# A change to a kernel

A Trainium2 kernel in raw Bass. Each change is traced through the code before it is run; then its result is given, and at the end why.

## The inputs

From the reference program:

~~~python
kernel_name = 'mk_flamingo_gated_d1_seqx_r2_9a48d0'
~~~

The reference program's inputs, by name, type and shape:

~~~text
x: float32 [16, 224, 512]
ctx_1024: float32 [16, 750, 512]
g_xattn: float32 [1]
g_ffn: float32 [1]
L0_ffn_gate_w: float32 [512, 8]
L0_ffn_w1: float32 [8, 512, 256]
L0_ffn_w2: float32 [8, 256, 512]
L0_ffn_w3: float32 [8, 512, 256]
~~~

## The kernel

This version passes the check below. Parts that the changes do not touch are left out, as marked.

~~~python
import concourse.bass as bass
from concourse import mybir
from contextlib import ExitStack
import numpy as np
F32 = mybir.dt.float32
F16 = mybir.dt.float16
I32 = mybir.dt.int32
U32 = mybir.dt.uint32
ALU = mybir.AluOpType
ACT = mybir.ActivationFunctionType
AX = mybir.AxisListType
B, S, D = 16, 224, 512
C = 750
E, HID, TOPK = 8, 256, 2
T = B * S
EPS = 1e-5
X_BITS = 10
TOP = 15
BIAS, MANT = 127, 23
HID_BITS = TOP - 2 * ((D - 1).bit_length() + TOP)
PARTS = ((0, 0), (0, 1), (1, 0))
A_BITS = -(D.bit_length() // 2)
ROOT = (BIAS + 1) // 2
P = 128
TT = S // 2
CR, NC = 125, 6
NQ = NC // 2
CS = CR + 1
KD = D // P
KH = HID // P
EB = T // P
TRASH = E * EB
NB = (T * TOPK) // P + E - 1
PEEL = 3
AHEAD = 2
NBM = NB + AHEAD
RING = 6
assert (NB - AHEAD - 1) % RING == 0
def hold(eng, sem, value):
    eng.wait_ge(sem, value)
    eng.nop(nofuse=True)
def later(i, n):
    return not isinstance(i, int) or i >= n
class Seq:
    def __init__(self, eng, sem, base=0):
        self.eng, self.sem, self.base, self.n = eng, sem, base, 0
    def done(self, ins):
        self.n += 1
        return ins.then_inc(self.sem, 1)
    def hold(self):
        hold(self.eng, self.sem, self.base + self.n)
    def settle(self):
        self.eng.wait_ge(self.sem, self.base + self.n)
def build(nc, x, ctx, g_xattn, g_ffn, gate_w, w1, w2, w3, out):
    xf_dram = nc.dram_tensor("xf_rows", (T + P, D), F32).ap()
    table = nc.dram_tensor("route_table", ((TRASH + 1) * P, 2), I32).ap()
    st = ExitStack()
    with st:
        def sb(name, shape, dt=F32):
            return st.enter_context(nc.sbuf_tensor(name, shape, dt))
        def ps(name, shape, dt=F32):
            return st.enter_context(nc.psum_tensor(name, shape, dt))
        def sem(name):
            return st.enter_context(nc.semaphore(name))
        w13 = sb("w13", [P, E * KD * 2 * 2 * HID], F16)
        w2s = sb("w2s", [P, E * KH * 2 * D], F16)
        w_raw = sb("w_raw", [P, KD * HID])
        w_sum = sb("w_sum", [P, 1])
        w_gsum = sb("w_gsum", [P, 1])
        w_exp = sb("w_exp", [P, 1], I32)
        w_expf = sb("w_expf", [P, 1])
        w_s = sb("w_s", [P, 1], I32)
        w_inv = sb("w_inv", [P, 3, E], I32)
        w1_s = sb("w1_s", [P, E])
        q_tmp = sb("q_tmp", [P, 2, E])
        Q = sb("Q", [P, E * 3])
        cols = [sb(f"cols{u}", [P, 3]) for u in range(2)]
        gate = sb("gate", [P, KD, E])
# ... lines 79 to 88 left out
        g_tanh = sb("g_tanh", [P, 2])
        ctx_raw = sb("ctx_raw", [P, NC, D])
        ctx_part = [[sb(f"ctx_part{u}{h}", [CR, NC, D], F16) for h in range(2)] for u in range(2)]
        ctxT_buf = [sb(f"ctxT{u}", [P, 2 * KD * NC * CS], F16) for u in range(2)]
        ctxT = [b[:, :].rearrange("p (g c) -> p g c", g=2 * KD) for b in ctxT_buf]
        ctx_sum = sb("ctx_sum", [P, 1])
        ctx_gsum = sb("ctx_gsum", [P, 1])
        ctx_exp = sb("ctx_exp", [P, 1], I32)
        ctx_expf = sb("ctx_expf", [P, 1])
        ctx_s = [sb(f"ctx_s{u}", [P, 1], I32) for u in range(2)]
        ctx_inv = sb("ctx_inv", [P, 1], I32)
        a_s = [sb(f"a_s{u}", [P, 1]) for u in range(2)]
        h_s = [sb(f"h_s{u}", [P, 1]) for u in range(2)]
        o_s = [sb(f"o_s{u}", [P, 1]) for u in range(2)]
        x_sb = [sb(f"x{u}", [TT, 2, D]) for u in range(2)]
        xn = sb("xn", [TT, 2, D])
        xnT = [sb(f"xnT{u}", [P, 2, KD, S], F16) for u in range(2)]
# ... lines 106 to 111 left out
        mv1 = sb("mv1", [TT, 2, 2])
# ... lines 113 to 120 left out
        M = sb("M", [TT, 2, E])
        R = sb("R", [TT, 2, E])
# ... lines 123 to 128 left out
        pos_f = sb("pos_f", [TT, 2 * TOPK])
        pos_i = [sb(f"pos_i{u}", [TT, 2 * TOPK], I32) for u in range(2)]
        route = [sb(f"route{u}", [TT, 2, TOPK, 2], I32) for u in range(2)]
        cnt_i = sb("cnt_i", [1, E], I32)
        nblk = sb("nblk", [1, E])
        first = sb("first", [1, E + 1])
        gap = sb("gap", [1, E])
        bidx = sb("bidx", [1, NBM])
        m_e = sb("m_e", [1, NBM])
        m_r = sb("m_r", [1, NBM])
        m_t = sb("m_t", [1, NBM])
        bmap = sb("bmap", [1, 2, NBM], I32)
        meta = [sb(f"meta{n}", [P, 2], I32) for n in range(RING)]
        score = [meta[n][:, 1:2].bitcast(F32) for n in range(RING)]
        words = [b[:, :].bitcast(I32) for b in ctxT_buf]
        init_i = words[1][:, 0:TRASH + 1]
# ... lines 145 to 159 left out
        dve_seq = sem("dve_seq")
        tanh_ready = sem("tanh_ready")
        table_ready = sem("table_ready")
        x_loaded = [sem(f"x_loaded{u}") for u in range(2)]
        ctx_loaded = [sem(f"ctx_loaded{q}") for q in range(NQ)]
        ctx_sum_ready, ctx_gsum_ready, ctx_scaled = (sem(n) for n in ("ctx_sum_ready", "ctx_gsum_ready", "ctx_scaled"))
        ctx_high, ctx_split = sem("ctx_high"), sem("ctx_split")
        a_high, a_split, xn_high = sem("a_high"), sem("a_split"), sem("xn_high")
        w_loaded, w_sum_ready, w_gsum_ready, w_scaled = (sem(n) for n in ("w_loaded", "w_sum_ready", "w_gsum_ready", "w_scaled"))
        w_high, w_split, q_ready, cols_ready = (sem(n) for n in ("w_high", "w_split", "q_ready", "cols_ready"))
        ctxT_made, ctxT_ready = sem("ctxT_made"), sem("ctxT_ready")
        h_made, a_ready, attn_part = sem("h_made"), sem("a_ready"), sem("attn_part")
        xn_ready = sem("xn_ready")
        small_made, small_ready = sem("small_made"), sem("small_ready")
        x2_ready, xf_ready = sem("x2_ready"), sem("xf_ready")
        mv1_ready, mv2_ready, rstd1_ready, rstd2_ready = (sem(n) for n in ("mv1_ready", "mv2_ready", "rstd1_ready", "rstd2_ready"))
# ... lines 176 to 188 left out
        hhT_made, hhT_ready = sem("hhT_made"), sem("hhT_ready")
        y_made, y_ready = sem("y_made"), sem("y_ready")
        added = sem("added")
        def batches(eng, body, seq=None, steps=0):
            for i in range(PEEL):
                body(i, i % 2, i // 2)
            pairs = (B - 1 - PEEL) // 2
            with eng.Fori(0, pairs) as it:
                if seq:
                    total, seq.base, seq.n = seq.base + seq.n, it * steps + (seq.base + seq.n), 0
                body(it * 2 + PEEL, PEEL % 2, it + PEEL // 2)
                body(it * 2 + (PEEL + 1), (PEEL + 1) % 2, it + (PEEL + 1) // 2)
                if seq:
                    assert seq.n == steps, seq.n
            if seq:
                seq.base, seq.n = total + pairs * steps, 0
            body(B - 1, (B - 1) % 2, (B - 1) // 2)
        def weight_at(kind, e, part):
            if kind == 2:
                return w2s[:, bass.ds(e * (KH * 2 * D), KH * 2 * D)].rearrange("p (k h n) -> p k h n", k=KH, h=2)[:, :, part, :]
            return w13[:, bass.ds(e * (KD * 4 * HID), KD * 4 * HID)].rearrange("p (k h n) -> p k h n", k=KD, h=2)[:, :, part, kind * HID:(kind + 1) * HID]
        def first_matrix(body, i, u, h):
            if not later(i, 1):
                body(0, 2, E - 1)
            elif u:
                body(h * 3 + 1, 0, h)
            else:
                body(h * 3, 2, h - 1)
        def second_matrix(body, i, u, h):
            if u:
                body(h * 3 + 2, 1, h)
# ... lines 220 to 227 left out
        def _(sp):
            def load_x(i, u):
                sp.dma_start(x_sb[u][:, :, :], x[bass.ds(i * S, S), :].rearrange("(t p) d -> p t d", p=TT)).then_inc(x_loaded[u], 16)
            def load_ctx(i, q):
                sp.dma_start(ctx_raw[0:CR, 2 * q:2 * q + 2, :],
                             ctx[bass.ds(i * C + 2 * q * CR, 2 * CR), :].rearrange("(c p) d -> p c d", p=CR)).then_inc(ctx_loaded[q], 16)
# ... lines 234 to 256 left out
            def store_norm(j):
                sp.wait_ge(xf_ready, j * 2 + 2)
                sp.dma_start(xf_dram[bass.ds(j * S, S), :].rearrange("(t p) d -> p t d", p=TT), xf[:, :, :]).then_inc(xf_stored, 16)
            def step(i, u, h, load_two=True):
                last = isinstance(i, int) and i == B - 1
                if later(i, 1):
                    store_rows(i - 1)
                    if not last:
                        load_x(i + 1, 1 - u)
                    store_norm(i - 1)
                if load_two:
                    for q in range(NQ - 1):
                        sp.wait_ge(ctx_split, i * NQ + (NQ + q + 1))
                        load_ctx(i + 2, q)
                second_matrix(load_weight, i, u, h)
                if load_two:
                    sp.wait_ge(ctx_split, i * NQ + 2 * NQ)
                    load_ctx(i + 2, NQ - 1)
                if not last:
                    first_matrix(load_weight, i + 1, 1 - u, h + u)
            for i in range(PEEL):
                step(i, i % 2, i // 2)
# ... lines 279 to 305 left out
        def _(pool):
# ... lines 307 to 326 left out
            seq.done(g.tensor_copy(ident16[:, :], ident[:, :]))
            def inv_std(mv, at, ready, out_ready, n):
                hold(pool, ready, n)
                seq.done(g.tensor_scalar(ve[:, at:at + 2], mv[:, :, 1], EPS, None, ALU.add))
                seq.hold()
                g.tensor_tensor(rstd[:, at:at + 2], ve[:, at:at + 2], neg_half[:, at:at + 2], ALU.pow).then_inc(out_ready, 1)
            def max_over_partitions(dst, src, ready, out_ready, n):
                hold(pool, ready, n)
                g.partition_all_reduce(dst, src, P, bass.bass_isa.ReduceOp.max).then_inc(out_ready, 1)
            def weight_sum(n, kind, e):
                max_over_partitions(w_gsum[:, :], w_sum[:, :], w_sum_ready, w_gsum_ready, n + 1)
            def exps(j):
                hold(pool, dl_ready, j + 1)
                g.tensor_tensor(ex[:, :, :].rearrange("p t e -> p (t e)"), euler[:, :], dl[:, :, :].rearrange("p t e -> p (t e)"), ALU.pow).then_inc(ex_ready, 1)
            def send_routes(j, v):
                hold(pool, route_ready, j + 1)
                for t in range(2):
                    for k in range(TOPK):
                        m = t * TOPK + k
                        g.indirect_dma_start(out=table, out_offset=bass.IndirectOffsetOnAxis(ap=pos_i[v][:, m:m + 1], axis=0),
                                             in_=route[v][:, t, k, :], in_offset=None).then_inc(routed[v], 16)
            max_over_partitions(ctx_gsum[:, :], ctx_sum[:, :], ctx_sum_ready, ctx_gsum_ready, 1)
            inv_std(mv1, 0, mv1_ready, rstd1_ready, 1)
            pool.wait_ge(table_ready, 48)
            def step(i, u, h):
                last = isinstance(i, int) and i == B - 1
                if not last:
                    max_over_partitions(ctx_gsum[:, :], ctx_sum[:, :], ctx_sum_ready, ctx_gsum_ready, i + 2)
                if later(i, 1):
                    inv_std(mv2, 2, mv2_ready, rstd2_ready, i)
                first_matrix(weight_sum, i, u, h)
                if later(i, 2):
                    exps(i - 2)
                if not last:
                    inv_std(mv1, 0, mv1_ready, rstd1_ready, i + 2)
                second_matrix(weight_sum, i, u, h)
                if later(i, 2):
                    send_routes(i - 2, u)
            batches(pool, step, seq, 4)
            inv_std(mv2, 2, mv2_ready, rstd2_ready, B)
            for j in (B - 2, B - 1):
                exps(j)
                send_routes(j, j % 2)
            pool.wait_ge(phase2, 1)
            for v in range(2):
                pool.wait_ge(routed[v], 16 * 2 * TOPK * B // 2)
# ... lines 373 to 391 left out
            for u in range(2):
                pool.wait_ge(gathered[u], 16 * ((NBM + 1 - u) // 2))
            pool.wait_ge(added, 16 * NB)
        @block.scalar
        def _(act):
            a = nc.scalar
            act.wait_ge(small_loaded, 48)
            a.activation(g_tanh[:, :], g_raw[:, :], ACT.Tanh).then_inc(tanh_ready, 1)
            def ctx_squares(i, u):
                for q in range(NQ):
                    hold(act, ctx_loaded[q], i * 16 + 16)
                if later(i, 2):
                    hold(act, attn_part, i * NQ - NQ)
                a.activation(ctx_part[u][0][:, :, :], ctx_raw[0:CR, :, :], ACT.Square, accum_out=ctx_sum[0:CR, :]).then_inc(ctx_sum_ready, 1)
            def weight_squares(n, kind, e):
                hold(act, w_loaded, n * 16 + 16)
                a.activation(weight_at(kind, e, 0), w_raw[:, :].rearrange("p (k n) -> p k n", k=(KD, KD, KH)[kind]), ACT.Square,
                             accum_out=w_sum[:, :]).then_inc(w_sum_ready, 1)
            def ctx_high_part(i, u, q):
                if q == 0:
                    hold(act, ctx_scaled, i + 1)
                    hold(act, ctx_sum_ready, i + 1)
                c = slice(2 * q, 2 * q + 2)
                a.activation(ctx_part[u][0][:, c, :], ctx_raw[0:CR, c, :], ACT.Copy, scale=ctx_s[u][0:CR, :].bitcast(F32)).then_inc(ctx_high, 1)
            def ctxT_out(i, u, c):
                act.wait_ge(ctxT_made, i * NC + c + 1)
                a.activation(ctxT[u][:, :, c * CS:c * CS + CR], T_half[c % 2], ACT.Copy).then_inc(ctxT_ready, 1)
            def gelu(i, u, q):
                n, m = i * NQ + q, (u + q) % 2
                act.wait_ge(h_made, n + 1)
                if later(i, 1) or q == 2:
                    act.wait_ge(a_split, n - 1)
                a.activation(a_f[m][:, :], H_ps[m][0:CR, 0:2 * S], ACT.Gelu_apprx_tanh, scale=h_s[u][0:CR, :]).then_inc(a_ready, 1)
                act.wait_ge(a_ready, n + 1)
                if later(i, 1):
                    act.wait_ge(attn_part, n + 1 - NQ)
                a.activation(a_part[0][:, 2 * q:2 * q + 2, :].rearrange("p c s -> p (c s)"), a_f[m][:, :], ACT.Copy, scale=a_s[u][0:CR, :]).then_inc(a_high, 1)
            def xfT_out(idx, t):
                act.wait_ge(small_made, idx + 1)
                a.activation(xfT[:, t, :, :], X_ps[:, 0:KD * TT].rearrange("p (k r) -> p k r", k=KD), ACT.Copy).then_inc(small_ready, 1)
            def xnT_high(idx, u, t):
                act.wait_ge(small_made, idx + 1)
                a.activation(xnT[u][:, 0, :, t * TT:(t + 1) * TT], X_ps[:, 0:KD * TT].rearrange("p (k r) -> p k r", k=KD), ACT.Copy, scale=2.0 ** X_BITS).then_inc(xn_high, 1)
            def weight_high(n, kind, e):
                hold(act, w_scaled, n + 1)
                hold(act, w_sum_ready, n + 1)
                a.activation(weight_at(kind, e, 0), w_raw[:, :].rearrange("p (k n) -> p k n", k=(KD, KD, KH)[kind]), ACT.Copy, scale=w_s[:, :].bitcast(F32)).then_inc(w_high, 1)
            act.wait_ge(pool_seq, POOL_START)
            ctx_squares(0, 0)
            for q in range(NQ):
                ctx_high_part(0, 0, q)
            for c in range(NC):
                ctxT_out(0, 0, c)
            for t in range(2):
                xnT_high(t, 0, t)
            act.wait_ge(table_ready, 48)
            def step(i, u, h):
                last = isinstance(i, int) and i == B - 1
                if not last:
                    ctx_squares(i + 1, 1 - u)
                first_matrix(weight_squares, i, u, h)
                gelu(i, u, 0)
                gelu(i, u, 1)
                if not last:
                    ctx_high_part(i + 1, 1 - u, 0)
                gelu(i, u, 2)
                if not last:
                    ctx_high_part(i + 1, 1 - u, 1)
                if later(i, 1):
                    for t in range(2):
                        xfT_out(i * 4 + t, t)
                first_matrix(weight_high, i, u, h)
                if not last:
                    for c in range(2):
                        ctxT_out(i + 1, 1 - u, c)
                    ctx_high_part(i + 1, 1 - u, 2)
                    for t in range(2):
                        xnT_high(i * 4 + 2 + t, 1 - u, t)
                second_matrix(weight_squares, i, u, h)
                if not last:
                    for c in range(2, NC):
                        ctxT_out(i + 1, 1 - u, c)
                second_matrix(weight_high, i, u, h)
            batches(act, step)
            for t in range(2):
                xfT_out((B - 1) * 4 + 2 + t, t)
            def rows_high(b, u):
                act.wait_ge(xgT_made, b + 1)
                a.activation(xgT[u][0], T_ps[u][:, :], ACT.Copy, scale=2.0 ** X_BITS).then_inc(xgT_high, 1)
            def hid_high(b):
                act.wait_ge(hhT_made, b + 1)
# ... lines 483 to 505 left out
        def _(dve):
# ... lines 507 to 512 left out
            def norm_stats(src, mv, ready):
# ... lines 514 to 516 left out
                for t in range(2):
                    last = v.bn_aggr(mv[:, t, :], stats[:, t, :])
                    if t == 0:
                        seq.done(last)
                last.then_inc(ready, 1)
            def scale_from(gmax, exp, expf, inv, s):
                seq.done(v.tensor_scalar(exp, gmax.bitcast(I32), MANT + 1, None, ALU.logical_shift_right))
                seq.settle()
                seq.done(v.tensor_scalar(expf, exp, float(ROOT), float(1 << MANT), ALU.add, ALU.mult))
                seq.settle()
                seq.done(v.tensor_scalar(inv, expf, float((TOP - 1) << MANT), None, ALU.subtract))
                return v.tensor_scalar(s, expf, -1.0, float((2 * BIAS + TOP - 1) << MANT), ALU.mult, ALU.add)
            def context_scale(i, u):
                dve.wait_ge(ctx_gsum_ready, i + 1)
                seq.done(scale_from(ctx_gsum[:, :], ctx_exp[:, :], ctx_expf[:, :], ctx_inv[:, :], ctx_s[u][:, :]))
                seq.settle()
                inv = ctx_inv[:, :].bitcast(F32)
                seq.done(v.tensor_scalar(a_s[u][:, :], ctx_s[u][:, :].bitcast(F32), 2.0 ** A_BITS, None, ALU.mult))
                seq.done(v.tensor_scalar(o_s[u][:, :], inv, inv, g_tanh[:, 0:1], ALU.mult, ALU.mult))
                seq.settle()
                seq.done(v.tensor_scalar(o_s[u][:, :], o_s[u][:, :], 2.0 ** -A_BITS, None, ALU.mult))
                seq.settle()
                v.tensor_scalar(h_s[u][:, :], inv, 2.0 ** -X_BITS, None, ALU.mult).then_inc(ctx_scaled, 1)
            def context_low(i, u, q):
                dve.wait_ge(ctx_high, i * NQ + q + 1)
                c = slice(2 * q, 2 * q + 2)
                v.scalar_tensor_tensor(ctx_part[u][1][:, c, :], ctx_raw[0:CR, c, :], ctx_s[u][0:CR, :].bitcast(F32), ctx_part[u][0][:, c, :],
                                       ALU.mult, ALU.subtract).then_inc(ctx_split, 1)
            def a_low(i, u, q):
                m = (u + q) % 2
                dve.wait_ge(a_high, i * NQ + q + 1)
                c = slice(2 * q, 2 * q + 2)
                high, low = (a_part[h][:, c, :].rearrange("p c s -> p (c s)") for h in range(2))
                v.scalar_tensor_tensor(low, a_f[m][:, :], a_s[u][0:CR, :], high, ALU.mult, ALU.subtract).then_inc(a_split, 1)
            def stats1(i, u, n_x):
                dve.wait_ge(x_loaded[u], n_x)
                norm_stats(x_sb[u], mv1, mv1_ready)
            def norm1(i, u):
                dve.wait_ge(mv1_ready, i + 1)
                dve.wait_ge(rstd1_ready, i + 1)
                if later(i, 1):
                    dve.wait_ge(small_made, i * 4 - 4 if later(i, 2) else 2)
                for t in range(2):
                    v.tensor_scalar(xn[:, t, :], x_sb[u][:, t, :], mv1[:, t, 0:1], rstd[:, t:t + 1], ALU.subtract, ALU.mult).then_inc(xn_ready, 1)
            def xnT_low(i, idx, u, t):
                dve.wait_ge(xn_high, i * 2 + t + 1)
                src = X_ps[:, 0:KD * TT].rearrange("p (k r) -> p k r", k=KD)
                high, low = (xnT[u][:, h, :, t * TT:(t + 1) * TT] for h in range(2))
                v.scalar_tensor_tensor(low, src, 2.0 ** X_BITS, high, ALU.mult, ALU.subtract).then_inc(small_ready, 1)
# ... lines 566 to 574 left out
            def norm2(j):
                dve.wait_ge(mv2_ready, j + 1)
                dve.wait_ge(rstd2_ready, j + 1)
                if later(j, 1):
                    dve.wait_ge(xf_stored, j * 16)
                    dve.wait_ge(small_made, j * 4 + 2)
                for t in range(2):
                    v.tensor_scalar(xf[:, t, :], x2[:, t, :], mv2[:, t, 0:1], rstd[:, 2 + t:3 + t], ALU.subtract, ALU.mult).then_inc(xf_ready, 1)
# ... lines 583 to 633 left out
                seq.done(v.reduce_sum(pos_f[:, :], pos_o[:, :, :, :].rearrange("p t k e -> p (t k) e"), AX.X))
                seq.settle()
                seq.done(v.tensor_copy(pos_i[u][:, :], pos_f[:, :]))
            def weight_scale(n, kind, e):
                dve.wait_ge(w_gsum_ready, n + 1)
                scale_from(w_gsum[:, :], w_exp[:, :], w_expf[:, :], w_inv[:, kind, bass.ds(e, 1)], w_s[:, :]).then_inc(w_scaled, 1)
                if kind == 0:
                    dve.wait_ge(w_scaled, n + 1)
                    seq.done(v.tensor_copy(w1_s[:, bass.ds(e, 1)], w_s[:, :].bitcast(F32)))
            def weight_low(n, kind, e):
                dve.wait_ge(w_high, n + 1)
                part = [weight_at(kind, e, h) for h in range(2)]
                v.scalar_tensor_tensor(part[1], w_raw[:, :].rearrange("p (k n) -> p k n", k=(KD, KD, KH)[kind]), w_s[:, :].bitcast(F32), part[0],
                                       ALU.mult, ALU.subtract).then_inc(w_split, 1)
            dve.wait_ge(tanh_ready, 1)
            stats1(0, 0, 16)
            context_scale(0, 0)
            context_low(0, 0, 0)
            norm1(0, 0)
            for q in range(1, NQ):
# ... lines 654 to 656 left out
            def step(i, u, h):
                last = isinstance(i, int) and i == B - 1
                j, w = i - 1, 1 - u
                if later(i, 1):
                    residual(j, w)
                    stats2(j)
                if later(i, 2):
                    route_top(i - 2)
                if not last:
                    context_scale(i + 1, w)
                first_matrix(weight_scale, i, u, h)
                a_low(i, u, 0)
                if later(i, 1):
                    norm2(j)
                a_low(i, u, 1)
                if not last:
                    stats1(i + 1, w, (h + u) * 16 + 16)
                    context_low(i + 1, w, 0)
                if later(i, 2):
                    route_pos(i - 2, u, h - 1)
                a_low(i, u, 2)
                if not last:
                    context_low(i + 1, w, 1)
                    norm1(i + 1, w)
                first_matrix(weight_low, i, u, h)
                if not last:
                    context_low(i + 1, w, 2)
                    for t in range(2):
                        xnT_low(i + 1, i * 4 + 2 + t, w, t)
                second_matrix(weight_scale, i, u, h)
                if later(i, 2):
                    route_scores(i - 2, u)
                second_matrix(weight_low, i, u, h)
# ... lines 690 to 719 left out
            seq.done(v.tensor_copy(bmap[:, 0, :], m_e[:, :]))
            one(v.tensor_scalar(bmap[:, 1, :], m_r[:, :], float(TRASH), None, ALU.add))
            v.engine_nop().then_inc(map_ready, 1)
            inv = w_inv[:, :, :].bitcast(F32)
            Qe = Q[:, :].rearrange("p (e c) -> p e c", c=3)
            seq.done(v.tensor_scalar(Qe[:, :, 0], inv[:, 0, :], 2.0 ** -X_BITS, None, ALU.mult))
            seq.done(v.tensor_scalar(Qe[:, :, 2], w1_s[:, :], 2.0 ** (HID_BITS - X_BITS), None, ALU.mult))
# ... lines 727 to 755 left out
        def _(pe):
            t_ = nc.tensor
            pe.wait_ge(pool_seq, POOL_START)
            def trans_ctx(i, u, c):
                n = i * NC + c
                pe.wait_ge(ctx_split, i * NQ + c // 2 + 1)
                if later(i, 1) or c >= 2:
                    pe.wait_ge(ctxT_ready, n - 1)
                for h in range(2):
                    for k in range(KD):
                        ins = t_.transpose(T_half[c % 2][:, h * KD + k, :], ctx_part[u][h][:, c, k * P:(k + 1) * P], ident16[0:CR, 0:CR])
                ins.then_inc(ctxT_made, 1)
# ... lines 768 to 785 left out
            def attend(i, u, q):
                pe.wait_ge(a_split, i * NQ + q + 1)
                if q == 0 and later(i, 1):
                    pe.wait_ge(x2_ready, i * 2)
                for c in (2 * q, 2 * q + 1):
                    for t in range(2):
                        for ha, hc in PARTS:
                            ins = t_.matmul(O_ps[t][0:TT, :], a_part[ha][:, c, t * TT:(t + 1) * TT], ctx_part[u][hc][:, c, :],
                                            start=c == 0 and (ha, hc) == PARTS[0], stop=c == NC - 1 and (ha, hc) == PARTS[-1])
                ins.then_inc(attn_part, 1)
            def rows_norm2(j, idx, t):
                pe.wait_ge(xf_ready, j * 2 + t + 1)
                small_trans(idx, xf[:, t, :])
            def rows_norm1(i, idx, t):
                pe.wait_ge(xn_ready, i * 2 + t + 1)
                small_trans(idx, xn[:, t, :])
            def logits(j):
                pe.wait_ge(small_ready, 4 * B if isinstance(j, int) and j == B - 1 else j * 4 + 6)
                if later(j, 1):
                    pe.wait_ge(pos_read, j)
                for t in range(2):
                    for k in range(KD):
                        ins = t_.matmul(lg_ps[:, t * E:(t + 1) * E], xfT[:, t, k, :], gate[:, k, :], start=k == 0, stop=k == KD - 1)
                ins.then_inc(logits_made, 1)
            def rank(j):
                pe.wait_ge(mask_ready, j + 1)
                if later(j, 1):
                    pe.wait_ge(pos_read, j)
                t_.matmul(rk_ps, lower[:, :], M[:, :, :].rearrange("p t e -> p (t e)"), start=True, stop=False)
                t_.matmul(rk_ps, ones[:, 0:TT], R[:, :, :].rearrange("p t e -> p (t e)"), start=False, stop=True).then_inc(rank_made, 1)
# ... lines 816 to 819 left out
                rows_norm1(0, t, t)
            def step(i, u, h):
                last = isinstance(i, int) and i == B - 1
                scores(i, u, 0)
                scores(i, u, 1)
                attend(i, u, 0)
                if later(i, 2):
                    rank(i - 2)
                scores(i, u, 2)
                if later(i, 1):
                    rows_norm2(i - 1, i * 4, 0)
                attend(i, u, 1)
                if later(i, 1):
                    rows_norm2(i - 1, i * 4 + 1, 1)
                if not last:
                    for c in range(2):
                        trans_ctx(i + 1, 1 - u, c)
                if later(i, 1):
                    logits(i - 1)
                if not last:
                    rows_norm1(i + 1, i * 4 + 2, 0)
                attend(i, u, 2)
                if not last:
                    rows_norm1(i + 1, i * 4 + 3, 1)
                    for c in range(2, NC):
                        trans_ctx(i + 1, 1 - u, c)
            batches(pe, step)
            rank(B - 2)
            for t in range(2):
# ... lines 849 to 886 left out
            def expert(b):
                return pe.value_load(bmap[0:1, 0, bass.ds(b, 1)], min_val=0, max_val=E - 1)
# ... lines 889 to 902 left out
            blocks(pe, step2)
            trans_hid(NB - 1)
            down(NB - 1, (NB - 1) % 2, expert(NB - 1), False)
DVE_STEPS = 84
POOL_START = 17
_INS = ['x', 'ctx_1024', 'g_xattn', 'g_ffn', 'L0_ffn_gate_w', 'L0_ffn_w1', 'L0_ffn_w2', 'L0_ffn_w3']
def kernel(**inputs):
# ... lines 910 to 913 left out
    for name in _INS:
# ... lines 915 to 918 left out
        args.append(nc.dram_tensor(f"in_{name}", a.shape, mybir.dt.from_np(a.dtype), kind="ExternalInput").ap())
    args.append(nc.dram_tensor("out_rows", (T + P, D), F32, kind="ExternalOutput").ap())
# ... lines 921 to 924 left out
~~~

## The check

Each version is built for the chip and then run in the instruction-level simulator with its race detector on. The run must end, and the outputs must be finite and agree with the reference within bounds. A version can fail by a data race, a semaphore race, a deadlock, NaN or inf, wrong values, a read of memory that it has not written, or a refusal by the build. The simulator fills memory that was never written with NaN and refuses most reads of bytes that still belong to an earlier tile. The race detector takes semaphore waits and drains, with what follows from them, as order. Queue order serves between TensorE's matmuls and transposes, except in the row-tile case below; on another engine it does not order a compute instruction's write after an earlier compute instruction's read, whatever the distance. It also counts as data races, when nothing orders them, two engines on one PSUM bank and 32-partition quadrant, reads included; two matmuls from different row tiles of one tiling mode into one bank and quadrant; and two Pool instructions in which different Q7 cores both read or both write the same 16 partitions, the cores being counted from each operand's start partition. A wait on an engine's compute instruction covers its earlier compute instructions. Most reads of SBUF or PSUM bytes last written under another tensor's name are refused, padding included.

## Change 1, to the kernel above

~~~diff
--- before.py
+++ after.py
@@ -67,12 +67,11 @@
         w_raw = sb("w_raw", [P, KD * HID])
         w_sum = sb("w_sum", [P, 1])
         w_gsum = sb("w_gsum", [P, 1])
-        w_exp = sb("w_exp", [P, 1], I32)
-        w_expf = sb("w_expf", [P, 1])
         w_s = sb("w_s", [P, 1], I32)
+        w_si = sb("w_si", [P, 1], I32)
         w_inv = sb("w_inv", [P, 3, E], I32)
         w1_s = sb("w1_s", [P, E])
-        q_tmp = sb("q_tmp", [P, 2, E])
+        q_tmp = w_raw[:, 0:2 * E].rearrange("p (n e) -> p n e", n=2)
         Q = sb("Q", [P, E * 3])
         cols = [sb(f"cols{u}", [P, 3]) for u in range(2)]
         gate = sb("gate", [P, KD, E])
@@ -91,15 +90,19 @@
         ctx_part = [[sb(f"ctx_part{u}{h}", [CR, NC, D], F16) for h in range(2)] for u in range(2)]
         ctxT_buf = [sb(f"ctxT{u}", [P, 2 * KD * NC * CS], F16) for u in range(2)]
         ctxT = [b[:, :].rearrange("p (g c) -> p g c", g=2 * KD) for b in ctxT_buf]
-        ctx_sum = sb("ctx_sum", [P, 1])
-        ctx_gsum = sb("ctx_gsum", [P, 1])
-        ctx_exp = sb("ctx_exp", [P, 1], I32)
-        ctx_expf = sb("ctx_expf", [P, 1])
+        squares = [sb(f"squares{n}", [P, KD * HID], F16) for n in range(2)]
+        ctx_sum = sb("ctx_sum", [P, NQ])
+        ctx_gsum = sb("ctx_gsum", [P, NQ])
+        ctx_max = sb("ctx_max", [P, 1])
+        exp_f = sb("exp_f", [P, 2])
+        exp_i = exp_f[:, 1:2].bitcast(I32)
         ctx_s = [sb(f"ctx_s{u}", [P, 1], I32) for u in range(2)]
-        ctx_inv = sb("ctx_inv", [P, 1], I32)
-        a_s = [sb(f"a_s{u}", [P, 1]) for u in range(2)]
-        h_s = [sb(f"h_s{u}", [P, 1]) for u in range(2)]
-        o_s = [sb(f"o_s{u}", [P, 1]) for u in range(2)]
+        ctx_inv = [sb(f"ctx_inv{u}", [P, 1], I32) for u in range(2)]
+        tanh_a = sb("tanh_a", [P, 1])
+        factors = sb("factors", [P, 6])
+        a_s = [factors[:, u:u + 1] for u in range(2)]
+        h_s = [factors[:, 2 + u:3 + u] for u in range(2)]
+        o_s = [factors[:, 4 + u:5 + u] for u in range(2)]
         x_sb = [sb(f"x{u}", [TT, 2, D]) for u in range(2)]
         xn = sb("xn", [TT, 2, D])
         xnT = [sb(f"xnT{u}", [P, 2, KD, S], F16) for u in range(2)]
@@ -129,16 +132,13 @@
         pos_f = sb("pos_f", [TT, 2 * TOPK])
         pos_i = [sb(f"pos_i{u}", [TT, 2 * TOPK], I32) for u in range(2)]
         route = [sb(f"route{u}", [TT, 2, TOPK, 2], I32) for u in range(2)]
-        cnt_i = sb("cnt_i", [1, E], I32)
-        nblk = sb("nblk", [1, E])
-        first = sb("first", [1, E + 1])
-        gap = sb("gap", [1, E])
+        nblk, first, gap = (xn[0:1, 1, n * 16:n * 16 + w] for n, w in enumerate((E, E + 1, E)))
+        cnt_i = xn[0:1, 1, 48:48 + E].bitcast(I32)
         bidx = sb("bidx", [1, NBM])
-        m_e = sb("m_e", [1, NBM])
-        m_r = sb("m_r", [1, NBM])
-        m_t = sb("m_t", [1, NBM])
+        m_e, m_r, m_t = (xn[0:1, 0, n * NBM:(n + 1) * NBM] for n in range(3))
         bmap = sb("bmap", [1, 2, NBM], I32)
-        meta = [sb(f"meta{n}", [P, 2], I32) for n in range(RING)]
+        meta_all = sb("meta", [P, RING, 2], I32)
+        meta = [meta_all[:, n, :] for n in range(RING)]
         score = [meta[n][:, 1:2].bitcast(F32) for n in range(RING)]
         words = [b[:, :].bitcast(I32) for b in ctxT_buf]
         init_i = words[1][:, 0:TRASH + 1]
@@ -163,6 +163,7 @@
         x_loaded = [sem(f"x_loaded{u}") for u in range(2)]
         ctx_loaded = [sem(f"ctx_loaded{q}") for q in range(NQ)]
         ctx_sum_ready, ctx_gsum_ready, ctx_scaled = (sem(n) for n in ("ctx_sum_ready", "ctx_gsum_ready", "ctx_scaled"))
+        factors_ready = sem("factors_ready")
         ctx_high, ctx_split = sem("ctx_high"), sem("ctx_split")
         a_high, a_split, xn_high = sem("a_high"), sem("a_split"), sem("xn_high")
         w_loaded, w_sum_ready, w_gsum_ready, w_scaled = (sem(n) for n in ("w_loaded", "w_sum_ready", "w_gsum_ready", "w_scaled"))
@@ -263,15 +264,16 @@
                     store_rows(i - 1)
                     if not last:
                         load_x(i + 1, 1 - u)
-                    store_norm(i - 1)
                 if load_two:
                     for q in range(NQ - 1):
                         sp.wait_ge(ctx_split, i * NQ + (NQ + q + 1))
                         load_ctx(i + 2, q)
-                second_matrix(load_weight, i, u, h)
+                if later(i, 1):
+                    store_norm(i - 1)
                 if load_two:
                     sp.wait_ge(ctx_split, i * NQ + 2 * NQ)
                     load_ctx(i + 2, NQ - 1)
+                second_matrix(load_weight, i, u, h)
                 if not last:
                     first_matrix(load_weight, i + 1, 1 - u, h + u)
             for i in range(PEEL):
@@ -330,11 +332,25 @@
                 seq.done(g.tensor_scalar(ve[:, at:at + 2], mv[:, :, 1], EPS, None, ALU.add))
                 seq.hold()
                 g.tensor_tensor(rstd[:, at:at + 2], ve[:, at:at + 2], neg_half[:, at:at + 2], ALU.pow).then_inc(out_ready, 1)
-            def max_over_partitions(dst, src, ready, out_ready, n):
-                hold(pool, ready, n)
-                g.partition_all_reduce(dst, src, P, bass.bass_isa.ReduceOp.max).then_inc(out_ready, 1)
-            def weight_sum(n, kind, e):
-                max_over_partitions(w_gsum[:, :], w_sum[:, :], w_sum_ready, w_gsum_ready, n + 1)
+            def scale_from(gmax, inv, s):
+                seq.done(g.tensor_scalar(exp_i, gmax.bitcast(I32), 0.5 ** (MANT + 1), None, ALU.mult))
+                seq.hold()
+                seq.done(g.tensor_scalar(exp_f[:, 0:1], exp_i, float(ROOT), float(1 << MANT), ALU.add, ALU.mult))
+                seq.hold()
+                seq.done(g.tensor_scalar(inv, exp_f[:, 0:1], float((TOP - 1) << MANT), None, ALU.subtract))
+                return g.tensor_scalar(s, exp_f[:, 0:1], -1.0, float((2 * BIAS + TOP - 1) << MANT), ALU.mult, ALU.add)
+            def context_scale(i, u):
+                hold(pool, ctx_sum_ready, i * NQ + NQ)
+                g.partition_all_reduce(ctx_gsum[:, :], ctx_sum[:, :], P, bass.bass_isa.ReduceOp.max).then_inc(ctx_gsum_ready, 1)
+                hold(pool, ctx_gsum_ready, i + 1)
+                seq.done(g.tensor_scalar(ctx_max[:, :], ctx_gsum[:, 0:1], ctx_gsum[:, 1:2], ctx_gsum[:, 2:3], ALU.max, ALU.max))
+                seq.hold()
+                scale_from(ctx_max[:, :], ctx_inv[u][:, :], ctx_s[u][:, :]).then_inc(ctx_scaled, 1)
+            def weight_scale(n, kind, e):
+                hold(pool, w_sum_ready, n + 1)
+                g.partition_all_reduce(w_gsum[:, :], w_sum[:, :], P, bass.bass_isa.ReduceOp.max).then_inc(w_gsum_ready, 1)
+                hold(pool, w_gsum_ready, n + 1)
+                scale_from(w_gsum[:, :], w_si[:, :], w_s[:, :]).then_inc(w_scaled, 1)
             def exps(j):
                 hold(pool, dl_ready, j + 1)
                 g.tensor_tensor(ex[:, :, :].rearrange("p t e -> p (t e)"), euler[:, :], dl[:, :, :].rearrange("p t e -> p (t e)"), ALU.pow).then_inc(ex_ready, 1)
@@ -345,24 +361,25 @@
                         m = t * TOPK + k
                         g.indirect_dma_start(out=table, out_offset=bass.IndirectOffsetOnAxis(ap=pos_i[v][:, m:m + 1], axis=0),
                                              in_=route[v][:, t, k, :], in_offset=None).then_inc(routed[v], 16)
-            max_over_partitions(ctx_gsum[:, :], ctx_sum[:, :], ctx_sum_ready, ctx_gsum_ready, 1)
+            context_scale(0, 0)
             inv_std(mv1, 0, mv1_ready, rstd1_ready, 1)
             pool.wait_ge(table_ready, 48)
+            context_scale(1, 1)
             def step(i, u, h):
                 last = isinstance(i, int) and i == B - 1
-                if not last:
-                    max_over_partitions(ctx_gsum[:, :], ctx_sum[:, :], ctx_sum_ready, ctx_gsum_ready, i + 2)
                 if later(i, 1):
                     inv_std(mv2, 2, mv2_ready, rstd2_ready, i)
-                first_matrix(weight_sum, i, u, h)
+                first_matrix(weight_scale, i, u, h)
+                if not last:
+                    inv_std(mv1, 0, mv1_ready, rstd1_ready, i + 2)
                 if later(i, 2):
                     exps(i - 2)
-                if not last:
-                    inv_std(mv1, 0, mv1_ready, rstd1_ready, i + 2)
-                second_matrix(weight_sum, i, u, h)
+                if not isinstance(i, int) or i + 2 < B:
+                    context_scale(i + 2, u)
+                second_matrix(weight_scale, i, u, h)
                 if later(i, 2):
                     send_routes(i - 2, u)
-            batches(pool, step, seq, 4)
+            batches(pool, step, seq, POOL_STEPS)
             inv_std(mv2, 2, mv2_ready, rstd2_ready, B)
             for j in (B - 2, B - 1):
                 exps(j)
@@ -397,20 +414,22 @@
             a = nc.scalar
             act.wait_ge(small_loaded, 48)
             a.activation(g_tanh[:, :], g_raw[:, :], ACT.Tanh).then_inc(tanh_ready, 1)
-            def ctx_squares(i, u):
-                for q in range(NQ):
-                    hold(act, ctx_loaded[q], i * 16 + 16)
-                if later(i, 2):
-                    hold(act, attn_part, i * NQ - NQ)
-                a.activation(ctx_part[u][0][:, :, :], ctx_raw[0:CR, :, :], ACT.Square, accum_out=ctx_sum[0:CR, :]).then_inc(ctx_sum_ready, 1)
+            def ctx_squares(i, q):
+                act.wait_ge(ctx_loaded[q], i * 16 + 16)
+                if later(i, 1) or q:
+                    act.wait_ge(ctx_sum_ready, i * NQ + q)
+                a.activation(squares[0][0:CR, :].rearrange("p (c d) -> p c d", c=2), ctx_raw[0:CR, 2 * q:2 * q + 2, :], ACT.Square,
+                             accum_out=ctx_sum[0:CR, q:q + 1]).then_inc(ctx_sum_ready, 1)
             def weight_squares(n, kind, e):
-                hold(act, w_loaded, n * 16 + 16)
-                a.activation(weight_at(kind, e, 0), w_raw[:, :].rearrange("p (k n) -> p k n", k=(KD, KD, KH)[kind]), ACT.Square,
-                             accum_out=w_sum[:, :]).then_inc(w_sum_ready, 1)
+                act.wait_ge(w_loaded, n * 16 + 16)
+                if later(n, 1):
+                    act.wait_ge(w_sum_ready, n)
+                a.activation(squares[1][:, :], w_raw[:, :], ACT.Square, accum_out=w_sum[:, :]).then_inc(w_sum_ready, 1)
             def ctx_high_part(i, u, q):
                 if q == 0:
-                    hold(act, ctx_scaled, i + 1)
-                    hold(act, ctx_sum_ready, i + 1)
+                    act.wait_ge(ctx_scaled, i + 1)
+                    if later(i, 2):
+                        act.wait_ge(attn_part, i * NQ - NQ)
                 c = slice(2 * q, 2 * q + 2)
                 a.activation(ctx_part[u][0][:, c, :], ctx_raw[0:CR, c, :], ACT.Copy, scale=ctx_s[u][0:CR, :].bitcast(F32)).then_inc(ctx_high, 1)
             def ctxT_out(i, u, c):
@@ -419,6 +438,8 @@
             def gelu(i, u, q):
                 n, m = i * NQ + q, (u + q) % 2
                 act.wait_ge(h_made, n + 1)
+                if q == 0:
+                    act.wait_ge(factors_ready, i + 1)
                 if later(i, 1) or q == 2:
                     act.wait_ge(a_split, n - 1)
                 a.activation(a_f[m][:, :], H_ps[m][0:CR, 0:2 * S], ACT.Gelu_apprx_tanh, scale=h_s[u][0:CR, :]).then_inc(a_ready, 1)
@@ -434,10 +455,10 @@
                 a.activation(xnT[u][:, 0, :, t * TT:(t + 1) * TT], X_ps[:, 0:KD * TT].rearrange("p (k r) -> p k r", k=KD), ACT.Copy, scale=2.0 ** X_BITS).then_inc(xn_high, 1)
             def weight_high(n, kind, e):
                 hold(act, w_scaled, n + 1)
-                hold(act, w_sum_ready, n + 1)
                 a.activation(weight_at(kind, e, 0), w_raw[:, :].rearrange("p (k n) -> p k n", k=(KD, KD, KH)[kind]), ACT.Copy, scale=w_s[:, :].bitcast(F32)).then_inc(w_high, 1)
             act.wait_ge(pool_seq, POOL_START)
-            ctx_squares(0, 0)
+            for q in range(NQ):
+                ctx_squares(0, q)
             for q in range(NQ):
                 ctx_high_part(0, 0, q)
             for c in range(NC):
@@ -445,32 +466,43 @@
             for t in range(2):
                 xnT_high(t, 0, t)
             act.wait_ge(table_ready, 48)
+            for q in range(NQ):
+                ctx_squares(1, q)
             def step(i, u, h):
                 last = isinstance(i, int) and i == B - 1
-                if not last:
-                    ctx_squares(i + 1, 1 - u)
+                w = 1 - u
+                if not last:
+                    ctx_high_part(i + 1, w, 0)
+                gelu(i, u, 0)
+                if not last:
+                    ctx_high_part(i + 1, w, 1)
+                gelu(i, u, 1)
                 first_matrix(weight_squares, i, u, h)
-                gelu(i, u, 0)
-                gelu(i, u, 1)
-                if not last:
-                    ctx_high_part(i + 1, 1 - u, 0)
+                if not last:
+                    ctx_high_part(i + 1, w, 2)
+                    ctxT_out(i + 1, w, 0)
+                    ctxT_out(i + 1, w, 1)
+                if later(i, 1):
+                    xfT_out(i * 4, 0)
                 gelu(i, u, 2)
-                if not last:
-                    ctx_high_part(i + 1, 1 - u, 1)
-                if later(i, 1):
-                    for t in range(2):
-                        xfT_out(i * 4 + t, t)
                 first_matrix(weight_high, i, u, h)
-                if not last:
-                    for c in range(2):
-                        ctxT_out(i + 1, 1 - u, c)
-                    ctx_high_part(i + 1, 1 - u, 2)
-                    for t in range(2):
-                        xnT_high(i * 4 + 2 + t, 1 - u, t)
+                if later(i, 1):
+                    xfT_out(i * 4 + 1, 1)
+                if not last:
+                    ctxT_out(i + 1, w, 2)
+                    if not isinstance(i, int) or i + 2 < B:
+                        ctx_squares(i + 2, 0)
+                    ctxT_out(i + 1, w, 3)
+                    if not isinstance(i, int) or i + 2 < B:
+                        ctx_squares(i + 2, 1)
                 second_matrix(weight_squares, i, u, h)
                 if not last:
-                    for c in range(2, NC):
-                        ctxT_out(i + 1, 1 - u, c)
+                    if not isinstance(i, int) or i + 2 < B:
+                        ctx_squares(i + 2, 2)
+                    xnT_high(i * 4 + 2, w, 0)
+                    ctxT_out(i + 1, w, 4)
+                    xnT_high(i * 4 + 3, w, 1)
+                    ctxT_out(i + 1, w, 5)
                 second_matrix(weight_high, i, u, h)
             batches(act, step)
             for t in range(2):
@@ -519,24 +551,12 @@
                     if t == 0:
                         seq.done(last)
                 last.then_inc(ready, 1)
-            def scale_from(gmax, exp, expf, inv, s):
-                seq.done(v.tensor_scalar(exp, gmax.bitcast(I32), MANT + 1, None, ALU.logical_shift_right))
-                seq.settle()
-                seq.done(v.tensor_scalar(expf, exp, float(ROOT), float(1 << MANT), ALU.add, ALU.mult))
-                seq.settle()
-                seq.done(v.tensor_scalar(inv, expf, float((TOP - 1) << MANT), None, ALU.subtract))
-                return v.tensor_scalar(s, expf, -1.0, float((2 * BIAS + TOP - 1) << MANT), ALU.mult, ALU.add)
-            def context_scale(i, u):
-                dve.wait_ge(ctx_gsum_ready, i + 1)
-                seq.done(scale_from(ctx_gsum[:, :], ctx_exp[:, :], ctx_expf[:, :], ctx_inv[:, :], ctx_s[u][:, :]))
-                seq.settle()
-                inv = ctx_inv[:, :].bitcast(F32)
-                seq.done(v.tensor_scalar(a_s[u][:, :], ctx_s[u][:, :].bitcast(F32), 2.0 ** A_BITS, None, ALU.mult))
-                seq.done(v.tensor_scalar(o_s[u][:, :], inv, inv, g_tanh[:, 0:1], ALU.mult, ALU.mult))
-                seq.settle()
-                seq.done(v.tensor_scalar(o_s[u][:, :], o_s[u][:, :], 2.0 ** -A_BITS, None, ALU.mult))
-                seq.settle()
-                v.tensor_scalar(h_s[u][:, :], inv, 2.0 ** -X_BITS, None, ALU.mult).then_inc(ctx_scaled, 1)
+            def context_factors(i, u):
+                dve.wait_ge(ctx_scaled, i + 1)
+                s, inv = ctx_s[u][:, :].bitcast(F32), ctx_inv[u][:, :].bitcast(F32)
+                seq.done(v.tensor_scalar(a_s[u][:, :], s, 2.0 ** A_BITS, None, ALU.mult))
+                seq.done(v.tensor_scalar(o_s[u][:, :], inv, inv, tanh_a[:, :], ALU.mult, ALU.mult))
+                v.tensor_scalar(h_s[u][:, :], inv, 2.0 ** -X_BITS, None, ALU.mult).then_inc(factors_ready, 1)
             def context_low(i, u, q):
                 dve.wait_ge(ctx_high, i * NQ + q + 1)
                 c = slice(2 * q, 2 * q + 2)
@@ -634,20 +654,19 @@
                 seq.done(v.reduce_sum(pos_f[:, :], pos_o[:, :, :, :].rearrange("p t k e -> p (t k) e"), AX.X))
                 seq.settle()
                 seq.done(v.tensor_copy(pos_i[u][:, :], pos_f[:, :]))
-            def weight_scale(n, kind, e):
-                dve.wait_ge(w_gsum_ready, n + 1)
-                scale_from(w_gsum[:, :], w_exp[:, :], w_expf[:, :], w_inv[:, kind, bass.ds(e, 1)], w_s[:, :]).then_inc(w_scaled, 1)
-                if kind == 0:
-                    dve.wait_ge(w_scaled, n + 1)
-                    seq.done(v.tensor_copy(w1_s[:, bass.ds(e, 1)], w_s[:, :].bitcast(F32)))
             def weight_low(n, kind, e):
                 dve.wait_ge(w_high, n + 1)
+                seq.done(v.tensor_copy(w_inv[:, kind, bass.ds(e, 1)], w_si[:, :]))
+                if kind == 0:
+                    seq.done(v.tensor_copy(w1_s[:, bass.ds(e, 1)], w_s[:, :].bitcast(F32)))
                 part = [weight_at(kind, e, h) for h in range(2)]
                 v.scalar_tensor_tensor(part[1], w_raw[:, :].rearrange("p (k n) -> p k n", k=(KD, KD, KH)[kind]), w_s[:, :].bitcast(F32), part[0],
                                        ALU.mult, ALU.subtract).then_inc(w_split, 1)
             dve.wait_ge(tanh_ready, 1)
+            seq.done(v.tensor_scalar(tanh_a[:, :], g_tanh[:, 0:1], 2.0 ** -A_BITS, None, ALU.mult))
             stats1(0, 0, 16)
-            context_scale(0, 0)
+            seq.settle()
+            context_factors(0, 0)
             context_low(0, 0, 0)
             norm1(0, 0)
             for q in range(1, NQ):
@@ -659,31 +678,32 @@
                 j, w = i - 1, 1 - u
                 if later(i, 1):
                     residual(j, w)
+                if not last:
+                    context_factors(i + 1, w)
+                    context_low(i + 1, w, 0)
+                if later(i, 1):
                     stats2(j)
+                a_low(i, u, 0)
+                if not last:
+                    context_low(i + 1, w, 1)
+                a_low(i, u, 1)
+                if later(i, 1):
+                    norm2(j)
+                if not last:
+                    context_low(i + 1, w, 2)
+                    stats1(i + 1, w, (h + u) * 16 + 16)
                 if later(i, 2):
                     route_top(i - 2)
-                if not last:
-                    context_scale(i + 1, w)
-                first_matrix(weight_scale, i, u, h)
-                a_low(i, u, 0)
-                if later(i, 1):
-                    norm2(j)
-                a_low(i, u, 1)
-                if not last:
-                    stats1(i + 1, w, (h + u) * 16 + 16)
-                    context_low(i + 1, w, 0)
+                a_low(i, u, 2)
+                if not last:
+                    norm1(i + 1, w)
+                first_matrix(weight_low, i, u, h)
+                if not last:
+                    xnT_low(i + 1, i * 4 + 2, w, 0)
                 if later(i, 2):
                     route_pos(i - 2, u, h - 1)
-                a_low(i, u, 2)
-                if not last:
-                    context_low(i + 1, w, 1)
-                    norm1(i + 1, w)
-                first_matrix(weight_low, i, u, h)
-                if not last:
-                    context_low(i + 1, w, 2)
-                    for t in range(2):
-                        xnT_low(i + 1, i * 4 + 2 + t, w, t)
-                second_matrix(weight_scale, i, u, h)
+                if not last:
+                    xnT_low(i + 1, i * 4 + 3, w, 1)
                 if later(i, 2):
                     route_scores(i - 2, u)
                 second_matrix(weight_low, i, u, h)
@@ -720,6 +740,7 @@
             seq.done(v.tensor_copy(bmap[:, 0, :], m_e[:, :]))
             one(v.tensor_scalar(bmap[:, 1, :], m_r[:, :], float(TRASH), None, ALU.add))
             v.engine_nop().then_inc(map_ready, 1)
+            seq.settle()
             inv = w_inv[:, :, :].bitcast(F32)
             Qe = Q[:, :].rearrange("p (e c) -> p e c", c=3)
             seq.done(v.tensor_scalar(Qe[:, :, 0], inv[:, 0, :], 2.0 ** -X_BITS, None, ALU.mult))
@@ -820,29 +841,33 @@
                 rows_norm1(0, t, t)
             def step(i, u, h):
                 last = isinstance(i, int) and i == B - 1
+                w = 1 - u
                 scores(i, u, 0)
                 scores(i, u, 1)
                 attend(i, u, 0)
+                if not last:
+                    trans_ctx(i + 1, w, 0)
+                    trans_ctx(i + 1, w, 1)
+                scores(i, u, 2)
+                if later(i, 1):
+                    rows_norm2(i - 1, i * 4, 0)
+                attend(i, u, 1)
+                if later(i, 1):
+                    rows_norm2(i - 1, i * 4 + 1, 1)
+                if not last:
+                    trans_ctx(i + 1, w, 2)
+                    trans_ctx(i + 1, w, 3)
                 if later(i, 2):
                     rank(i - 2)
-                scores(i, u, 2)
-                if later(i, 1):
-                    rows_norm2(i - 1, i * 4, 0)
-                attend(i, u, 1)
-                if later(i, 1):
-                    rows_norm2(i - 1, i * 4 + 1, 1)
-                if not last:
-                    for c in range(2):
-                        trans_ctx(i + 1, 1 - u, c)
-                if later(i, 1):
-                    logits(i - 1)
                 if not last:
                     rows_norm1(i + 1, i * 4 + 2, 0)
                 attend(i, u, 2)
                 if not last:
                     rows_norm1(i + 1, i * 4 + 3, 1)
-                    for c in range(2, NC):
-                        trans_ctx(i + 1, 1 - u, c)
+                    trans_ctx(i + 1, w, 4)
+                    trans_ctx(i + 1, w, 5)
+                if later(i, 1):
+                    logits(i - 1)
             batches(pe, step)
             rank(B - 2)
             for t in range(2):
@@ -903,7 +928,8 @@
             blocks(pe, step2)
             trans_hid(NB - 1)
             down(NB - 1, (NB - 1) % 2, expert(NB - 1), False)
-DVE_STEPS = 84
+DVE_STEPS = 68
+POOL_STEPS = 21
 POOL_START = 17
 _INS = ['x', 'ctx_1024', 'g_xattn', 'g_ffn', 'L0_ffn_gate_w', 'L0_ffn_w1', 'L0_ffn_w2', 'L0_ffn_w3']
 def kernel(**inputs):
~~~

### Trace

1. The hunks, in the diff's order.
- Buffers: `w_exp` and `w_expf` go and `w_si` is new. `q_tmp` becomes a view of `w_raw`. New are `squares`, `ctx_sum`/`ctx_gsum` `[P, NQ]`, `ctx_max`, `exp_f` and its view `exp_i`, two `ctx_inv`, and `tanh_a`. `factors` now holds `a_s`, `h_s` and `o_s`.
- The routing scratch moves into `xn`, and `meta` becomes slices of `meta_all`.
- Semaphore `factors_ready` is new.
- SP: `store_norm` and the second weight load move later.
- Pool: it takes over scale computation (`scale_from`, `context_scale`, `weight_scale`), the context's one batch further ahead, with `POOL_STEPS`.
- ACT: squares go to `squares`, three sums per batch, two batches ahead.
- DVE: `context_factors` replaces `context_scale`; a copy of `w_si` is added in `weight_low`, and the copy of `w_s` moves there; the step is reordered; `DVE_STEPS` is 68.
- PE: the transposes, `rank` and `logits` are reordered.

2. Do the views hold? NB = 56 + 7 = 63 and NBM = 65, so `m_e, m_r, m_t` use 195 of 512 floats of row half 0. `nblk`, `first`, `gap` and `cnt_i` start at 0, 16, 32 and 48, with widths of at most 9. They are disjoint. The last reads of `xn` are PE transposes, and `xnT_low` waits on `xn_high`, which follows `small_made`. `q_tmp` stays under the name `w_raw`. These close, except that `ctx_sum`'s memset for partitions 125 to 127 is left out.

3. Do the step counts match? Pool, per pair: two `inv_std` per step give 4, `context_scale` 1+3 twice gives 8, and three weight matrices at 3 give 9. The total is 21, as `POOL_STEPS` says. DVE: the context part drops from 7 to 2 per step (−10 per pair). The weights drop from 3·3+1 to 3+1 (−6). 84 − 16 = 68, so the asserts hold.

4. Is `g.tensor_scalar(exp_i, gmax.bitcast(I32), 0.5 ** (MANT + 1), ...)` equal to the shift? It multiplies in fp32 and converts to int32. The Trainium skill does not say how that conversion rounds. Truncation gives the old value; rounding up gives a power of two that is one smaller. `inv` and `s` derive from the same `exp_f[:, 0:1]`, so they stay reciprocal, and a smaller `s` cannot overflow fp16. No wrong value follows.

5. Pool hazards inside `scale_from`: the writes to `exp_i` and `exp_f[:, 0:1]` are each separated by `seq.hold()`. The last `s` instruction reads `exp_f`, and the next call's first hold covers it before `exp_f[:, 0:1]` is rewritten. `ctx_s[u]` is rewritten for i+2 after `hold(pool, ctx_sum_ready, ...)`. That stems from `ctx_loaded`, which stems from `ctx_split` of i+1, past every reader of batch i. `w_si` is read before `w_split`, and the next load presumably waits on that; `load_weight` is left out.

6. ACT: `ctx_squares(i + 2, q)` overwrites `ctx_sum`. Step i opened with `act.wait_ge(ctx_scaled, i + 2)`, after Pool reduced batch i+1. `squares[0]` is reused only after a wait on `ctx_sum_ready` at i·3+q. Both are ordered.

7. DVE: who reads `o_s[w]` before `context_factors(i + 1, w)` writes it? Take i = 1, u = 1, w = 0. `residual(0, 0)` is the consumer of the attention output scale for batch 0, buffer 0. Its body is left out, but `o_s` has no printed reader and its parity argument is w. The next call is `context_factors(2, 0)`, which runs `dve.wait_ge(ctx_scaled, 3)` and then writes `a_s[0]`, `o_s[0]` and `h_s[0]`. Batches 0 and 2 share `o_s[0]`.

8. Does `ctx_scaled >= 3` cover that read? Pool's `context_scale(2, 0)` runs in its step 0, after ACT's squares of batch 2. Those depend on loads and on `ctx_split` of batch 1, all of which precede `residual(0, 0)` on DVE. Nothing after the residual enters the chain. The old `context_scale` reached its `o_s` write after several `seq.settle()` calls on instructions later than `residual`, `stats2` and `route_top`. Those settles went with the removed block. The two `seq.done` writes here have no settle before them, and `stats2` now comes later. Queue order on DVE does not order this write after the earlier read. The Trainium skill's VectorE page likewise says the DRAIN does not make neighbouring dependent instructions safe (measured there for read-after-write). A middle trip, i = 7, has the same shape: `residual(6, 0)`, then `context_factors(8, 0)`.

9. Do `a_s[w]` and `h_s[w]` share the fault? Their readers are `gelu(i-1)` and `a_low(i-1, w, 2)`. `a_high` is waited on by `a_low`, and many settles of the previous step, such as `route_pos`'s for i of 3 or more, follow `a_low`. At early trips PE's `attend(i - 1, w, 2)` waits on `a_split` before it raises `attn_part`, which the left-out `residual` likely waits on. The exposed one is `o_s`.

10. What of the last loop trip? `pairs = (16 - 1 - 3) // 2 = 6`, so at it = 5 the bodies are i = 13 and i = 14, both symbolic. The guard `not isinstance(i, int) or i + 2 < B` is then true, and at i = 14 ACT calls `ctx_squares(16, 0)`, which waits for `ctx_loaded[0] >= 16*16 + 16 = 272`. Sixteen batches give 256 in all. SP's tail is left out, but `load_two` exists to stop at the end, and a load of batch 16 would start at row 12000, past the 16·750 rows. ACT would wait for ever. Pool would likewise wait for `ctx_sum_ready >= 51`.

11. Other waits in step i: PE's `trans_ctx` 2 and 3 need `ctxT_ready` for c = 0 and 1, which ACT issues before `xfT_out` and `gelu(i, u, 2)`. `rows_norm1` needs `xfT_out` 1, after the first `weight_high`. Pool scales that matrix before its blocking `exps`. `logits(i-1)` needs `pos_read`, which `route_pos(i-2)` gives after the first `xnT_low`. No cycle appears before i = 14.

12. Ranking: the unordered `o_s` write after `residual` is met at i = 1. It holds on every schedule unless the left-out body ends in its own wait. The hang at i = 14 comes much later. The forecast is a data race first, with the end-of-loop hang behind it.

Verdict before the run: it fails with a data race (chance of passing: 3 in 100).

### Result

The version failed with a data race.

~~~text
RaceCondition: Single-core race (core 0)
WRITE(factors) without proper synchronization with prior op READ(factors) which is DVE instruction #38, but this WRITE is only synchronized with DVE instructions through #35.
Prior Instruction I-2091 : DVE TensorScalarPtr out=[dt.float32@x2_set+512:[[1024, 112], [1, 512]]] in=[dt.float32@bank5_set:[[512, 112], [1, 512]], dt.float32@factors_set+4:[[6, 112], [1, 1]], dt.float32@x0_set+512:[[1024, 112], [1, 512]]] op0=AluOpType.mult reverse0=False op1=AluOpType.add reverse1=False apply_transpose=False is_tensor_scalar_addr=False is_scalar_tensor_tensor=True is_tensor_tensor_scan=False negate_second_output=False  update:S[x2_ready]++1
Current Instruction I-2094 : DVE TensorScalarPtr out=[dt.float32@factors_set+4:[[6, 128], [1, 1]]] in=[dt.float32@ctx_inv0_set:[[1, 128], [1, 1]], dt.float32@ctx_inv0_set:[[1, 128], [1, 1]], dt.float32@tanh_a_set:[[1, 128], [1, 1]]] op0=AluOpType.mult reverse0=False op1=AluOpType.mult reverse1=False apply_transpose=False is_tensor_scalar_addr=False is_scalar_tensor_tensor=False is_tensor_tensor_scan=False negate_second_output=False  update:S[dve_seq]++1
~~~

## Trying a fix

Steps 7 and 8 found it: I-2091, DVE #38, reads `factors` column 4, `o_s[0]`; I-2094 rewrites it, ordered only through #35. A wait on `x2_ready` supplies the order. Step 10's hang needs batch 14 peeled, so that both `i + 2 < B` guards act.

~~~diff
--- before.py
+++ after.py
@@ -194,5 +194,5 @@
             for i in range(PEEL):
                 body(i, i % 2, i // 2)
-            pairs = (B - 1 - PEEL) // 2
+            pairs = (B - 1 - PEEL) // 2 - 1
             with eng.Fori(0, pairs) as it:
                 if seq:
@@ -204,5 +204,6 @@
             if seq:
                 seq.base, seq.n = total + pairs * steps, 0
-            body(B - 1, (B - 1) % 2, (B - 1) // 2)
+            for i in range(PEEL + 2 * pairs, B):
+                body(i, i % 2, i // 2)
         def weight_at(kind, e, part):
             if kind == 2:
@@ -553,4 +554,6 @@
                 last.then_inc(ready, 1)
             def context_factors(i, u):
+                if later(i, 2):
+                    dve.wait_ge(x2_ready, i * 2 - 2)
                 dve.wait_ge(ctx_scaled, i + 1)
                 s, inv = ctx_s[u][:, :].bitcast(F32), ctx_inv[u][:, :].bitcast(F32)
~~~

At `context_factors(2, 0)` the wait asks for 2, the count `residual(0, 0)` reaches, and it covers earlier `a_low` reads too. Five pairs cover batches 3 to 12; 13 to 15 follow with integer indices, so no square or scale of batch 16 is asked for. The semaphore bases use the new `pairs`. The main risk is another unordered reuse in left-out lines, since the first race stopped the run early. Chance of passing: 66 in 100.

The patched version passed the check.

The run confirms that both faults are gone on its schedule (the patched version was not run on a chip); neither hunk was tested alone. The try's "both `i + 2 < B` guards" miscounts: four are printed, three on ACT and one on Pool. That one residual adds 2 to `x2_ready` leans on a left-out body. The patch cures both faults and keeps the change's new order; since `batches` is shared, it unrolls 13 and 14 on DVE and PE too.

## Why change 1 failed

The first rule comes from the check's text: on DVE, queue order does not order a write after an earlier read. The old `context_scale` had several `seq.settle()` calls, on instructions issued after the residual, before its `o_s` write. The second rule: a Python guard on `i` that comes out true for every symbolic index, such as `not isinstance(i, int) or i + 2 < B`, cuts nothing there. Before the change the printed bodies given to `batches` asked for nothing past i + 1, at most batch 15.

Whether a chip would be harmed by this race is unclear. The Trainium skill's VectorE page measures stale same-engine reads after writes; the race here is a write after a scalar read.

The trace in hindsight. The forecast was right, and steps 7 and 8 decided it. Step 4's "Truncation gives the old value" is slightly too strong: Pool's ordinary elementwise path computes in fp32, so bits just below a multiple of 2^24 can round up before the conversion back, which the same step's argument for rounding up covers.

Step 7 inferred the reader from the left-out `residual`; the message fits it. Steps 2, 5 and 11 lean on a left-out memset, `load_weight`, and `small_trans` and `route_pos`; step 10 leans on SP's left-out tail.

Step 10's second fault recounts correctly, but no run showed it by itself: the race came first, and the patched version already has it mended.

To carry over. When a multi-step computation with its settles moves off an engine, check that each remaining write to a reused buffer is still ordered after its earlier readers, same-engine ones included, by a wait on a reader or on anything that follows from its completion, or, for a same-engine reader, by an explicit drain. Where a guard `i + 2 < B` is bypassed for symbolic i, check the last loop trip.
